# A change to a kernel

A Trainium2 kernel in Tile for eight cores. Each change is traced through the code before it is run; then its result is given, and at the end why.

## The inputs

From the reference program:

~~~python
kernel_name = 'mk_adj_preln_d1_adj_r2_b2a7dd'
_drawn_inputs = setup_float32
def setup_float32(seed: int=0):
    np.random.seed(seed)
    _w = jnp.asarray
    def _rec_inputs():
        import jax
        import jax.numpy as jnp
        _gk = jax.random.key(0)
        x = 7.22e-05 + 1 * jax.random.normal(jax.random.fold_in(_gk, 1), (4096, 512), jnp.float32)
        _a = jax.random.bernoulli(jax.random.fold_in(_gk, 2), 0.00195312, (4096, 4096))
        _a = jnp.logical_or(_a, jnp.swapaxes(_a, -1, -2))
        _a = jnp.logical_or(_a, jnp.eye(4096, dtype=bool))
        _af = _a.astype(jnp.float32)
        adj = _af
        return (x, adj)
    x, adj = _rec_inputs()
    def _L0_gnn_setup():
        import jax, jax.numpy as jnp
        import numpy as np
        N = 4096
        D = 512
        key = jax.random.key(0)
        ks = jax.random.split(key, 13)
        w_scale = 1.0 / np.sqrt(D)
        inp = {'query': jax.random.normal(ks[0], (N, D), dtype=jnp.float32), 'key': jax.random.normal(ks[1], (N, D), dtype=jnp.float32), 'value': jax.random.normal(ks[2], (N, D), dtype=jnp.float32), 'adj_matrix': jax.random.randint(ks[3], (N, N), 0, 2).astype(jnp.float32), 'Wq': jax.random.normal(ks[4], (D, D), dtype=jnp.float32) * w_scale, 'bq': jax.random.normal(ks[5], (D,), dtype=jnp.float32) * 0.01, 'Wk': jax.random.normal(ks[6], (D, D), dtype=jnp.float32) * w_scale, 'bk': jax.random.normal(ks[7], (D,), dtype=jnp.float32) * 0.01, 'Wv': jax.random.normal(ks[8], (D, D), dtype=jnp.float32) * w_scale, 'bv': jax.random.normal(ks[9], (D,), dtype=jnp.float32) * 0.01, 'Wm': jax.random.normal(ks[10], (D, D), dtype=jnp.float32) * w_scale, 'bm': jax.random.normal(ks[11], (D,), dtype=jnp.float32) * 0.01}
        return inp
    _L0_gnn_all = _L0_gnn_setup()
    _L0_gnn_in = {k: v for k, v in _L0_gnn_all.items() if k in ('key', 'value', 'Wq', 'bq', 'Wk', 'bk', 'Wv', 'bv', 'Wm', 'bm')}
    del _L0_gnn_all
    return {'x': x, 'adj': adj, 'L0_gnn_key': _L0_gnn_in['key'], 'L0_gnn_value': _L0_gnn_in['value'], 'L0_gnn_Wq': _L0_gnn_in['Wq'], 'L0_gnn_bq': _L0_gnn_in['bq'], 'L0_gnn_Wk': _L0_gnn_in['Wk'], 'L0_gnn_bk': _L0_gnn_in['bk'], 'L0_gnn_Wv': _L0_gnn_in['Wv'], 'L0_gnn_bv': _L0_gnn_in['bv'], 'L0_gnn_Wm': _L0_gnn_in['Wm'], 'L0_gnn_bm': _L0_gnn_in['bm']}
def setup_float32(seed=0):
    import zlib
    import numpy as np
    out = dict(_drawn_inputs(seed))
    spreads = {}
    factors = {'L0_gnn_bq': 64.0, 'L0_gnn_bk': 64.0, 'L0_gnn_bv': 6.089, 'L0_gnn_bm': 5.69}
    for name, (base, spread) in spreads.items():
        noise = np.random.default_rng([zlib.crc32(name.encode()), seed]).standard_normal(out[name].shape)
        drawn = base * np.exp(spread * noise) if base else spread * noise
        out[name] = jnp.asarray(drawn.astype(out[name].dtype))
    for name, factor in factors.items():
        out[name] = (out[name] * factor).astype(out[name].dtype)
    return out
def setup_inputs():
    return {k: jnp.asarray(v).astype(jnp.bfloat16) for k, v in setup_float32(0).items()}
~~~

## The kernel

This version passes the check below.

~~~python
from contextlib import ExitStack
import concourse.bass as bass
from concourse import mybir
from concourse.libnrt import PhysicalAddress, get_dma_mask_from_physical, logical_to_physical_core_id
from concourse.masks import make_identity
BF = mybir.dt.bfloat16
F32 = mybir.dt.float32
ACT = mybir.ActivationFunctionType
ALU = mybir.AluOpType
AX = mybir.AxisListType
N, D, P, R = 4096, 512, 128, 8
ROWS = N // R
NT = ROWS // P
DC = D // P
MC = N // P
OC = D // R
NEG = -1e9
SCALE = 1.0 / 64.0 / NEG
THR = 1e-5 / 1e9
EPS = 1e-5
def input_shard_spec():
    rows = ("core_a", "core_b", "hbm")
    return {"x": (rows, None), "adj": (rows, None), "L0_gnn_Wm": (rows, None), "L0_gnn_bm": (rows,)}
def kernel(tc, ins, outs):
    nc = tc.nc
    x, adj = ins["x"], ins["adj"]
    key, value = ins["L0_gnn_key"], ins["L0_gnn_value"]
    Wq, Wk, Wv, Wm = (ins["L0_gnn_W" + c] for c in "qkvm")
    bq, bk, bv, bm = (ins["L0_gnn_b" + c] for c in "qkvm")
    out = outs[0]
    groups = [list(range(R))]
    with (
        tc.sbuf_pool(name="const", bufs=1) as cp,
        tc.sbuf_pool(name="small", bufs=2) as sp,
        tc.sbuf_pool(name="hp", bufs=4) as hp,
        tc.psum_pool(name="ps_s", bufs=2) as ps_s,
        tc.psum_pool(name="ps_u", bufs=2) as ps_u,
        ExitStack() as stage,
    ):
        ps_m = stage.enter_context(tc.psum_pool(name="ps_m", bufs=2))
        xs = cp.tile([P, NT, D], BF, name="xs")
        wqk = cp.tile([P, 2, DC, D], BF, name="wqk")
        wqT, wk = wqk[:, 0], wqk[:, 1]
        wv = cp.tile([P, DC, D], BF, name="wv")
        wm = cp.tile([OC, D], BF, name="wm")
        wmT = cp.tile([P, DC, OC], BF, name="wmT")
        keyT = cp.tile([P, DC, N], BF, name="keyT")
        adjs = cp.tile([P, NT, N], BF, name="adjs")
        vals = cp.tile([P, MC, D], BF, name="vals")
        bcol = cp.tile([P, 3, DC], BF, name="bcol")
        bm_row = cp.tile([1, OC], BF, name="bm_row")
        tbs = [cp.tile([P, N], F32, name=f"tb{t}") for t in range(NT)]
        order = tc.manual_schedule(
            engines={
                mybir.EngineType.PE, mybir.EngineType.DVE, mybir.EngineType.Activation, mybir.EngineType.SP
            }
        )
        order.__enter__()
        warm = cp.tile([P, D], BF, name="warm")
        nc.vector.memset(warm[:], 0.0)
        brow = cp.tile([3 * DC, P], BF, name="brow")
        def load_x(t, n=1):
            nc.sync.dma_start(
                out=xs[:, t : t + n, :], in_=x[t * P : (t + n) * P, :].rearrange("(t p) d -> p t d", p=P)
            )
        load_x(0)
        load_x(1)
        nc.sync.dma_start_transpose(out=wqT[:], in_=Wq[:, :])
        for c in range(2):
            sl = slice(2 * c, 2 * c + 2)
            rw = slice(c * 256, c * 256 + 256)
            nc.sync.dma_start(out=wk[:, sl, :], in_=Wk[rw, :].rearrange("(c p) d -> p c d", p=P))
        for i, b in enumerate((bq, bk, bv)):
            nc.gpsimd.dma_start(out=brow[i * DC : (i + 1) * DC, :], in_=b.rearrange("(c p) -> c p", p=P))
        adj_r = adj.rearrange("(t p) m -> p t m", p=P)
        for g in range(8):
            cols = slice(g * 512, (g + 1) * 512)
            nc.sync.dma_start_transpose(out=keyT[:, :, cols], in_=key[cols, :])
            if g == 0:
                load_x(2, 2)
                nc.sync.dma_start(out=wm[:], in_=Wm[:, :])
                nc.sync.dma_start(out=bm_row[:], in_=bm[None, :])
            if g == 6:
                nc.sync.dma_start(out=wv[:], in_=Wv.rearrange("(c p) d -> p c d", p=P))
            nc.sync.dma_start(out=adjs[:, 0:2, cols], in_=adj_r[:, 0:2, cols])
        def load_adj(t, half, eng=nc.sync):
            cols = slice(half * 2048, half * 2048 + 2048)
            eng.dma_start(out=adjs[:, t, cols], in_=adj_r[:, t, cols])
        val_r = value.rearrange("(c p) d -> p c d", p=P)
        def load_value(g, eng=nc.sync, n=4):
            eng.dma_start(out=vals[:, g * 2 : g * 2 + n, :], in_=val_r[:, g * 2 : g * 2 + n, :])
        load_adj(2, 0)
        ident = cp.tile([P, P], BF, name="ident")
        make_identity(nc, ident[:])
        ones = cp.tile([1, P], BF, name="ones")
        nc.gpsimd.memset(ones[:], 1.0)
        epst = cp.tile([P, 1], F32, name="epst")
        nc.vector.memset(epst[:], EPS)
        hT = cp.tile([P, DC, ROWS], BF, name="hT")
        mv = cp.tile([P, NT, 2], F32, name="mv")
        rstd = cp.tile([P, NT], F32, name="rstd")
        def stats(t):
            st = hp.tile([P, 6], F32, name="st")
            nc.vector.bn_stats(out=st[:], in_=xs[:, t, :])
            nc.vector.bn_aggr(out=mv[:, t, :], in_=st[:])
            tt = slice(t, t + 1)
            nc.scalar.activation(out=rstd[:, tt], in_=mv[:, t, 1:2], func=ACT.Sqrt, bias=epst[:], scale=1.0)
        hs = [None] * NT
        def normalize(t):
            tt = slice(t, t + 1)
            nc.vector.reciprocal(out=rstd[:, tt], in_=rstd[:, tt])
            hs[t] = hp.tile([P, D], BF, name="h")
            nc.vector.tensor_scalar(
                out=hs[t][:], in0=xs[:, t, :], scalar1=mv[:, t, 0:1], scalar2=rstd[:, tt],
                op0=ALU.subtract, op1=ALU.mult,
            )
        def transpose_h(t):
            pt = ps_u.tile([P, DC, P], BF, name="pt", tag="pu")
            for c in range(DC):
                nc.tensor.transpose(pt[:, c, :], hs[t][:, c * P : (c + 1) * P], ident[:])
            if t < 2:
                nc.vector.tensor_scalar(
                    out=hT[:, :, t * P : (t + 1) * P], in0=pt[:], scalar1=0.0, scalar2=None, op0=ALU.max
                )
            else:
                nc.scalar.activation(out=hT[:, :, t * P : (t + 1) * P], in_=pt[:], func=ACT.Relu)
        pw = ps_u.tile([P, D], F32, name="pw", tag="pu")
        def keep_warm(n):
            for _ in range(n):
                nc.tensor.matmul(pw[:], warm[:, 0:P], warm[:], start=True, stop=True)
        qb = cp.tile([P, DC, ROWS], BF, name="qb")
        qT = cp.tile([P, DC, ROWS], BF, name="qT")
        crow = cp.tile([P, NT], F32, name="crow")
        def project_q(t):
            tt = slice(t * P, (t + 1) * P)
            pq = ps_m.tile([P, DC, P], F32, name="pq", tag="m")
            for i in range(DC):
                for c in range(DC):
                    nc.tensor.matmul(
                        pq[:, i, :], wqT[:, c, i * P : (i + 1) * P], hT[:, c, tt],
                        start=c == 0, stop=c == DC - 1,
                    )
                if t == 0 and i == 2:
                    transpose_h(1)
            nc.vector.tensor_tensor(
                out=qb[:, :, tt], in0=pq[:], in1=bcol[:, 0, :].unsqueeze(2).to_broadcast([P, DC, P]), op=ALU.add
            )
        def project_k(t):
            tt = slice(t * P, (t + 1) * P)
            pq = ps_m.tile([P, DC, P], F32, name="pk", tag="m")
            for i in range(DC):
                for c in range(DC):
                    nc.tensor.matmul(
                        pq[:, i, :], wk[:, c, i * P : (i + 1) * P], qb[:, c, tt], start=c == 0, stop=c == DC - 1
                    )
            nc.vector.tensor_scalar(
                out=qT[:, 0:2, tt], in0=pq[:, 0:2, :], scalar1=SCALE, scalar2=None, op0=ALU.mult
            )
            nc.scalar.activation(out=qT[:, 2:4, tt], in_=pq[:, 2:4, :], func=ACT.Copy, scale=SCALE)
        def row_const(t):
            tt = slice(t * P, (t + 1) * P)
            pc = ps_u.tile([P, 1], F32, name="pc", tag="pu")
            for c in range(DC):
                nc.tensor.matmul(pc[:], qb[:, c, tt], bcol[:, 1, c : c + 1], start=c == 0, stop=c == DC - 1)
            nc.vector.tensor_scalar(
                out=crow[:, t : t + 1], in0=pc[:], scalar1=SCALE, scalar2=None, op0=ALU.mult
            )
        keep_warm(8)
        stats(0)
        normalize(0)
        stats(1)
        transpose_h(0)
        pbt = ps_u.tile([P, 3 * DC], BF, name="pbt", tag="pu")
        nc.tensor.transpose(pbt[:], brow[:], ident[0 : 3 * DC, 0 : 3 * DC])
        nc.scalar.copy(out=bcol[:].rearrange("p a b -> p (a b)"), in_=pbt[:])
        normalize(1)
        project_q(0)
        project_q(1)
        project_k(0)
        stats(2)
        project_k(1)
        row_const(0)
        row_const(1)
        stats(3)
        bvb = cp.tile([P, DC, P], BF, name="bvb")
        nc.gpsimd.tensor_copy(out=bvb[:], in_=bcol[:, 2, :].unsqueeze(2).to_broadcast([P, DC, P]))
        sm = cp.tile([P, NT, 2], F32, name="sm")
        rs = cp.tile([P, NT], F32, name="rs")
        mx = cp.tile([P, NT, 4], F32, name="mx")
        MW = 1024
        def magnitude(t, g):
            cols = slice(g * MW, (g + 1) * MW)
            nc.scalar.activation(out=adjs[:, t, cols], in_=tbs[t][:, cols], func=ACT.Abs)
        def scores(t, m0, w=MW, pool=ps_s, mag=True):
            if w < MW and m0 == 0:
                head[t] = ps_s.tile([P, MW], F32, name="ps", tag="ps")
            ps = head[t][:, m0 : m0 + w] if w < MW else pool.tile([P, w], F32, name="ps", tag="ps")
            for s in range(0, w, 512):
                for c in range(DC):
                    nc.tensor.matmul(
                        ps[:, s : s + 512], qT[:, c, t * P : (t + 1) * P], keyT[:, c, m0 + s : m0 + s + 512],
                        start=c == 0, stop=c == DC - 1,
                    )
            cols = slice(m0, m0 + w)
            nc.vector.scalar_tensor_tensor(
                out=tbs[t][:, cols], in0=ps[:], scalar=crow[:, t : t + 1], in1=adjs[:, t, cols],
                op0=ALU.add, op1=ALU.mult,
            )
            if w == MW and mag:
                magnitude(t, m0 // MW)
        def flag(t, g):
            f = adjs[:, t, g * MW : (g + 1) * MW]
            nc.vector.tensor_scalar(out=f, in0=f, scalar1=THR, scalar2=None, op0=ALU.is_lt)
        def fill(t, g):
            cols = slice(g * MW, (g + 1) * MW)
            tb = tbs[t][:, cols]
            nc.vector.tensor_tensor_reduce(
                out=tb, in0=adjs[:, t, cols], in1=tb, op0=ALU.add, op1=ALU.max,
                scale=NEG, scalar=-3e38, accum_out=mx[:, t, g : g + 1],
            )
        pT = [tb[:].bitcast(BF)[:, 0:N].rearrange("p (c n) -> p c n", n=P) for tb in tbs]
        nms = [None] * NT
        def softmax_half(t, k):
            if k == 0:
                nms[t] = sp.tile([P, 1], F32, name="nm")
                nc.vector.tensor_reduce(out=nms[t][:], in_=mx[:, t, :], axis=AX.X, op=ALU.max, negate=True)
            cols = slice(k * (N // 2), (k + 1) * (N // 2))
            nc.scalar.activation(
                out=adjs[:, t, cols], in_=tbs[t][:, cols], func=ACT.Exp, bias=nms[t][:], scale=1.0,
                accum_out=sm[:, t, k : k + 1],
            )
            nc.sync.dma_start_transpose(
                out=pT[t][:, k * (MC // 2) : (k + 1) * (MC // 2), :], in_=adjs[:, t, cols]
            )
        def softmax(t):
            softmax_half(t, 0)
            softmax_half(t, 1)
        def row_scale(t):
            tt = slice(t, t + 1)
            nc.vector.tensor_tensor(out=rs[:, tt], in0=sm[:, t, 0:1], in1=sm[:, t, 1:2], op=ALU.add)
            nc.vector.reciprocal(out=rs[:, tt], in_=rs[:, tt])
        m2 = wqk[:].rearrange("p a c d -> p (a c d)")[:, 0 : R * (DC + 1) * OC].rearrange(
            "p (r c f) -> p r c f", r=R, f=OC
        )
        m2_mine = cp.tile([P, DC + 1, OC], BF, name="m2_mine")
        def combine_out():
            p2 = ps_u.tile([P, DC + 1, OC], F32, name="p2", tag="pu")
            for i in range(DC + 1):
                for c in range(DC):
                    lhsT = wv[:, c, i * P : (i + 1) * P] if i < DC else bvb[:, c, :]
                    nc.tensor.matmul(
                        p2[:, i, :], lhsT, wmT[:, c, :], start=c == 0, stop=i < DC and c == DC - 1
                    )
            nc.tensor.matmul(p2[:, DC, :], ones[:], bm_row[:], start=False, stop=True)
            nc.scalar.copy(out=m2_mine[:], in_=p2[:])
            with tc.collective(replica_groups=groups, shared_outs=[m2], sems=1) as cc:
                inc = cc.remote_dma_broadcast_einops(
                    m2.rearrange("p r c f -> p r (c f)"), m2_mine[:].rearrange("p c f -> p (c f)"),
                    remote_sem=cc.sems[0], repeat="R p f -> S p R f",
                )
                cc.wait_inc(cc.sems[0], inc, acquire=[m2])
        head = [None] * 2
        scores(0, 0, 512)
        normalize(2)
        scores(1, 0, 512)
        normalize(3)
        nc.scalar.activation(out=warm[:, 0:1], in_=epst[:], func=ACT.Exp)
        scores(0, 512, 512)
        transpose_h(2)
        scores(1, 512, 512)
        magnitude(0, 0)
        transpose_h(3)
        magnitude(1, 0)
        flag(0, 0)
        fill(0, 0)
        project_q(2)
        pwt = ps_u.tile([P, DC, OC], BF, name="pwt", tag="pu")
        for c in range(DC):
            nc.tensor.transpose(pwt[:, c, :], wm[:, c * P : (c + 1) * P], ident[0:OC, 0:OC])
        nc.scalar.copy(out=wmT[:], in_=pwt[:])
        flag(1, 0)
        project_q(3)
        scores(0, 1024)
        project_k(2)
        row_const(2)
        fill(1, 0)
        flag(0, 1)
        scores(1, 1024)
        project_k(3)
        row_const(3)
        stage.close()
        ps_x = stage.enter_context(tc.psum_pool(name="ps_x", bufs=1))
        fill(0, 1)
        flag(1, 1)
        scores(0, 2048)
        fill(1, 1)
        scores(1, 2048, pool=ps_x, mag=False)
        combine_out()
        load_adj(2, 1, nc.scalar)
        magnitude(1, 2)
        flag(0, 2)
        fill(0, 2)
        scores(0, 3072)
        load_value(0, nc.scalar)
        load_value(2, nc.scalar)
        flag(1, 2)
        flag(0, 3)
        fill(0, 3)
        softmax_half(0, 0)
        scores(1, 3072)
        load_value(4)
        load_value(6)
        load_adj(3, 0)
        softmax_half(0, 1)
        xb = tbs[0][:, N // 2 :].rearrange("p (t d) -> p t d", d=D)
        def out_bias(t):
            nc.vector.tensor_tensor(
                out=xb[:, t, :].rearrange("p (r f) -> p r f", f=OC),
                in0=xs[:, t, :].rearrange("p (r f) -> p r f", f=OC), in1=m2[:, :, DC, :], op=ALU.add,
            )
        pus = [None] * NT
        def pv(t, k):
            if k == 0:
                pus[t] = ps_u.tile([P, D], F32, name="pu", tag="pu")
            for c in range(k * 8, k * 8 + 8):
                nc.tensor.matmul(pus[t][:], pT[t][:, c, :], vals[:, c, :], start=c == 0, stop=c == MC - 1)
        us, uTs = [None] * NT, [None] * NT
        def u_evac(t):
            us[t] = sp.tile([P, D], BF, name="u")
            nc.scalar.activation(out=us[t][:], in_=pus[t][:], func=ACT.Copy, scale=rs[:, t : t + 1])
        def u_transpose(t):
            put = ps_m.tile([P, DC, P], BF, name="put", tag="m")
            for c in range(DC):
                nc.tensor.transpose(put[:, c, :], us[t][:, c * P : (c + 1) * P], ident[:])
            uTs[t] = sp.tile([P, DC, P], BF, name="uT")
            nc.vector.tensor_copy(out=uTs[t][:], in_=put[:])
        dst = out.rearrange("(r t p) f -> t p r f", r=R, t=NT)
        o = wv
        def project_out(t):
            po = ps_m.tile([P, D], F32, name="po", tag="m")
            for c in range(DC):
                nc.tensor.matmul(po[:], uTs[t][:, c, :], m2[:, :, c, :], start=c == 0, stop=c == DC - 1)
            if t == 0:
                nc.vector.tensor_tensor(out=o[:, t, :], in0=po[:], in1=xb[:, t, :], op=ALU.add)
            else:
                finish(t, po, slice(0, D))
        puT = {}
        def pvT(t, d, parts=(0, 1)):
            if 0 in parts:
                puT[t, d] = ps_u.tile([P, P], F32, name="put", tag="pu")
            pu = puT[t, d]
            for c in range(parts[0] * MC // 2, (parts[-1] + 1) * MC // 2):
                nc.tensor.matmul(
                    pu[:], vals[:, c, d * P : (d + 1) * P], pT[t][:, c, :], start=c == 0, stop=c == MC - 1
                )
            if 1 not in parts:
                return
            if d == 0:
                uTs[t] = sp.tile([P, DC, P], BF, name="uT")
            copy = nc.vector.tensor_copy if (t == 1 and d > 0) or (t == NT - 1 and d == DC - 1) else nc.scalar.copy
            copy(out=uTs[t][:, d, :], in_=pu[:])
        def finish(t, po, cols):
            nc.vector.scalar_tensor_tensor(
                out=o[:, t, cols], in0=po[:], scalar=rs[:, t : t + 1], in1=xb[:, t, cols],
                op0=ALU.mult, op1=ALU.add,
            )
        H = D // 2
        pos = [None] * 2
        def project_last(c):
            for k in range(2):
                if c == 0:
                    pos[k] = ps_s.tile([P, H], F32, name="poh", tag="ps")
                nc.tensor.matmul(
                    pos[k][:], uTs[3][:, c, :], m2[:, k * R // 2 : (k + 1) * R // 2, c, :],
                    start=c == 0, stop=c == DC - 1,
                )
                if c == DC - 1:
                    finish(3, pos[k], slice(k * H, (k + 1) * H))
        load_value(8)
        load_value(10)
        load_adj(3, 1)
        load_value(12)
        load_value(14)
        scores(2, 0, pool=ps_x)
        fill(1, 2)
        flag(1, 3)
        scores(2, 1024)
        fill(1, 3)
        softmax(1)
        row_scale(0)
        scores(2, 2048)
        scores(2, 3072, pool=ps_x)
        stage.close()
        ps_m = stage.enter_context(tc.psum_pool(name="ps_n", bufs=2))
        flag(2, 0)
        fill(2, 0)
        pv(0, 0)
        scores(3, 0)
        flag(2, 1)
        fill(2, 1)
        scores(3, 1024)
        flag(2, 2)
        fill(2, 2)
        pv(0, 1)
        flag(2, 3)
        fill(2, 3)
        softmax(2)
        scores(3, 2048)
        flag(3, 0)
        fill(3, 0)
        scores(3, 3072)
        flag(3, 1)
        fill(3, 1)
        pv(0, 2)
        pv(0, 3)
        flag(3, 2)
        fill(3, 2)
        flag(3, 3)
        fill(3, 3)
        u_evac(0)
        pvT(1, 0, (0,))
        pvT(1, 1, (0,))
        u_transpose(0)
        pvT(1, 0, (1,))
        softmax(3)
        pvT(1, 1, (1,))
        row_scale(1)
        for t in range(NT):
            out_bias(t)
        pvT(1, 2)
        pvT(1, 3)
        project_out(0)
        row_scale(2)
        pvT(2, 0)
        project_out(1)
        pvT(2, 1)
        pvT(2, 2)
        pvT(2, 3)
        row_scale(3)
        pvT(3, 0)
        project_out(2)
        pvT(3, 1)
        project_last(0)
        pvT(3, 2)
        project_last(1)
        pvT(3, 3)
        project_last(2)
        project_last(3)
        order.__exit__(None, None, None)
        every = keyT[:].rearrange("p t (r f) -> p t r f", r=R)
        pieces = [(t, slice(0, P), slice(0, D)) for t in range(NT - 1)] + [
            (NT - 1, slice(h * 64, h * 64 + 64), slice(k * H, (k + 1) * H)) for k in range(2) for h in range(2)
        ]
        with tc.collective(replica_groups=groups, shared_outs=[keyT[:]], sems=len(pieces)) as cc:
            for arm in tc.SwitchCoreId([mybir.EngineType.Pool, mybir.EngineType.SP], n=256):
                rank = arm.logical % R
                ranks = [
                    logical_to_physical_core_id(arm.logical - rank + r, arm.node_id_4 & 1, trn_type="TRN2")
                    for r in range(R)
                ]
                root = PhysicalAddress.from_phys(ranks[0])
                if rank == 0:
                    total = sum(get_dma_mask_from_physical(r, ranks[0]).bit_count() for r in ranks[1:])
                    cc.wait_entry_barrier(synchronizes=[])
                    for t in range(NT):
                        for cols in sorted({c.start: c for tt, _, c in pieces if tt == t}.items()):
                            nc.sync.dma_start(out=dst[t][:, 0, cols[1]], in_=o[:, t, cols[1]])
                        for sem, (tt, rows, cols) in zip(cc.sems, pieces):
                            if tt == t:
                                cc.wait_inc(sem, total, acquire=[every[rows, t, 1:, cols]])
                                nc.sync.dma_start(out=dst[t][rows, 1:, cols], in_=every[rows, t, 1:, cols])
                    continue
                for sem, (t, rows, cols) in zip(cc.sems, pieces):
                    cc.remote_dma(
                        every[rows, t, rank, cols], o[rows, t, cols], remote_sem=sem, pid=root.pnc,
                        routing_id=root.rid, dma_engine_mask=get_dma_mask_from_physical(ranks[rank], ranks[0]),
                    )
~~~

## The check

Each version is built for the chip and then run in the instruction-level simulator with its race detector on. The run must end, and the outputs must be finite and agree with the reference within bounds. A version can fail by a data race, a semaphore race, a deadlock, NaN or inf, wrong values, a read of memory that it has not written, or a refusal by the build. The simulator fills memory that was never written with NaN and refuses most reads of bytes that still belong to an earlier tile. Tile gives a tile its slot at its first write; tiles of one tag take their slots in the order in which the code first writes them, while other ready work may be reordered; a deadlock over slots is found when the kernel is built.

## Change 1, to the kernel above

~~~diff
--- before.py
+++ after.py
@@ -96,6 +96,7 @@
         nc.gpsimd.memset(ones[:], 1.0)
         epst = cp.tile([P, 1], F32, name="epst")
         nc.vector.memset(epst[:], EPS)
+        expt = cp.tile([P, 1], F32, name="expt")
         hT = cp.tile([P, DC, ROWS], BF, name="hT")
         mv = cp.tile([P, NT, 2], F32, name="mv")
         rstd = cp.tile([P, NT], F32, name="rstd")
@@ -104,11 +105,12 @@
             nc.vector.bn_stats(out=st[:], in_=xs[:, t, :])
             nc.vector.bn_aggr(out=mv[:, t, :], in_=st[:])
             tt = slice(t, t + 1)
-            nc.scalar.activation(out=rstd[:, tt], in_=mv[:, t, 1:2], func=ACT.Sqrt, bias=epst[:], scale=1.0)
+            nc.gpsimd.tensor_scalar(
+                out=rstd[:, tt], in0=mv[:, t, 1:2], scalar1=EPS, scalar2=-0.5, op0=ALU.add, op1=ALU.pow
+            )
         hs = [None] * NT
         def normalize(t):
             tt = slice(t, t + 1)
-            nc.vector.reciprocal(out=rstd[:, tt], in_=rstd[:, tt])
             hs[t] = hp.tile([P, D], BF, name="h")
             nc.vector.tensor_scalar(
                 out=hs[t][:], in0=xs[:, t, :], scalar1=mv[:, t, 0:1], scalar2=rstd[:, tt],
@@ -165,6 +167,7 @@
             nc.vector.tensor_scalar(
                 out=crow[:, t : t + 1], in0=pc[:], scalar1=SCALE, scalar2=None, op0=ALU.mult
             )
+        nc.scalar.activation(out=expt[:], in_=epst[:], func=ACT.Exp)
         keep_warm(8)
         stats(0)
         normalize(0)
@@ -264,7 +267,6 @@
         normalize(2)
         scores(1, 0, 512)
         normalize(3)
-        nc.scalar.activation(out=warm[:, 0:1], in_=epst[:], func=ACT.Exp)
         scores(0, 512, 512)
         transpose_h(2)
         scores(1, 512, 512)
@@ -347,7 +349,8 @@
         puT = {}
         def pvT(t, d, parts=(0, 1)):
             if 0 in parts:
-                puT[t, d] = ps_u.tile([P, P], F32, name="put", tag="pu")
+                pool, tag = (ps_m, "m") if (t, d) == (1, 1) else (ps_u, "pu")
+                puT[t, d] = pool.tile([P, P], F32, name="put", tag=tag)
             pu = puT[t, d]
             for c in range(parts[0] * MC // 2, (parts[-1] + 1) * MC // 2):
                 nc.tensor.matmul(
~~~

### Trace

1. The hunks in order.
   - A new tile `expt` [128,1] F32 in pool `const`.
   - `stats` swaps the ScalarE Sqrt for `nc.gpsimd.tensor_scalar` with add then pow (-0.5), writing `rstd[:, tt]`.
   - `normalize` loses its VectorE reciprocal.
   - An Exp ACTIVATE into `expt` is placed before `keep_warm(8)`.
   - The Exp into `warm[:, 0:1]` is removed.
   - In `pvT`, the tile for (1,1) moves from `ps_u` tag "pu" to `ps_m` tag "m".

2. `expt` space. It adds 4 bytes per partition, perhaps padded. Bytes per partition of the large tiles:
   - xs 4096, wqk 8192, wv 4096, wm 1024, wmT 512, keyT 32768, adjs 32768, vals 32768, tbs 4×16384=65536: sum 181760.
   - warm 1024, brow 256, ident 256, ones 256, hT 4096, qb 4096, qT 4096, bvb 1024, m2_mine 640: 15744, giving 197504.
   - Small pool: tags nm, u, uT with two buffers each: 2×(4+1024+1024)=4104. hp: st 4×24, h 4×1024=4192. Sum 205800.
   - Remaining: bcol 24, bm_row 128, epst 4, mv 32, rstd 16, crow 16, sm 32, rs 16, mx 64, expt 4: 336, giving 206136.
   - The usable space is about 208 KiB, so about 6,700 bytes remain. Padding of small tiles to 32 bytes adds under 400. It fits.

3. Is the pow on GpSimd legal? Both operands `mv` and `rstd` lie in SBUF, so the PSUM ban is not touched. The immediates are fp32. The values are (var+1e-5)^-0.5 with var near 1, hence positive and finite. The Trainium skill does not say which ALU ops GpSimd takes; nothing printed forbids it, and tensor_scalar with pow is an ordinary ALU form. The value equals the reciprocal of the square root computed before.

4. Order of `rstd`. Writer `nc.gpsimd.tensor_scalar`; reader VectorE `scalar2=rstd[:, tt]`. Tile tracks the RAW and emits the semaphore. Pool is absent from `manual_schedule`'s engine set, yet `nc.gpsimd.tensor_copy` into `bvb` already sits within it, consumed by PE. Could Pool's own order produce a cycle? Ahead of `combine_out` in the code, Pool holds brow DMAs, make_identity, memset of ones, four stats ops and the bvb copy. Stats needs only VectorE's `bn_aggr`, and bvb needs bcol from ScalarE. `stats(0)` precedes `normalize(0)` on VectorE. The bvb copy is traced after stats(3); if the scheduler puts it earlier it waits for `pbt`, which needs brow and ident, not normalize(2). No cycle closes.

5. The shared port pair: a GpSimd op reading SBUF can be blocked by a VectorE op, but only for that instruction. This costs time only.

6. Exp into `expt`. It reads `epst`, memset by VectorE earlier in program order, so the input is written. `expt` is never read. Exp of 1e-5 is finite. The old write of `warm[:, 0:1]` had no value consumer after `keep_warm(8)`, since `keep_warm` is called once. Removing it also removes a WAR wait on the matmuls, which protected nothing else. Table sets: Relu, Copy and Abs are filler functions; Sqrt no longer appears anywhere, and loads are inserted by the compiler anyway.

7. The removed reciprocal also wrote `rstd` in place; the only other reader is `normalize`. No stale reader remains.

8. `pvT(1,1)`'s slot. At this point `ps_m` is the pool `ps_n`, bufs 2, since `ps_m = stage.enter_context(... "ps_n" ...)` rebinds the enclosing variable before the call. Banks: ps_s has [P,1024] F32, two banks ×2 = 4; ps_u 2; ps_n 2: total 8. A [P,P] F32 tile is 512 bytes and fits one bank.

9. Tag "m" first-write order: pvT(1,1) first half takes slot 0; `u_transpose(0)` `put` takes slot 1; then `po` of `project_out(0)`, project_out(1) and project_out(2) each needs one of the two slots free. Slot 0 is freed by pvT(1,1)'s copy to `uTs[1]`, issued well before `project_out(0)`. PE order: both pvT halves precede it. No wait points forward.

10. Tag "pu": previously pus[0], (1,0), (1,1), (1,2)... Now pus[0], (1,0), (1,2), (1,3). (1,0) needs the slot of `p2`, evacuated long ago by `combine_out`. (1,2) takes pus[0]'s slot, freed by `u_evac(0)`, which is issued earlier on ScalarE. (1,3) takes (1,0)'s slot, freed by its ScalarE copy.

11. Does `u_evac(0)` have its input? `rs[:,0]` comes from `row_scale(0)`, earlier on VectorE. `uTs[1]` is assigned in pvT(1,0) second part, before (1,1) second part reads it. The "uT" order is uTs[0] in `u_transpose(0)`, then uTs[1].

12. Are accumulation groups mixed in a bank? (1,0) and (1,1) are open together across `u_transpose(0)`, in ps_u and ps_n. Their banks differ, and `put`'s transpose clears only its own slot's bank, slot 1. The partial sums survive.

13. Nothing found is certain or likely to fail. The riskiest new access is the GpSimd pow write of `rstd`, closed by Tile's dependency to `scalar2=rstd[:, tt]`; the residual doubt is build acceptance of pow there. A pass is forecast.

Verdict before the run: it passes the check (chance of passing: 83 in 100).

### Result

The version was refused by the build.

~~~text
AssertionError: tensor_scalar on nc.gpsimd: op0=add and op1=pow must each be one of bypass, add, subtract, mult, max, min, is_equal, is_gt, is_ge, is_le, is_lt, the Pool engine's TENSOR_SCALAR op set (neuron-cc: NCC_IXCG966 "Instruction engine check failed (Pool)"; a bit-vector op pair is a Vector-engine-only form there, NCC_IBIR766). not_equal and the bit-vector ops run on nc.vector.tensor_scalar; divide, pow, mod and abs_max on neither engine's tensor_scalar
~~~

## Why change 1 failed

Another version passed the same check. Against the failing version:

~~~diff
--- before.py
+++ after.py
@@ -100,14 +100,15 @@
         hT = cp.tile([P, DC, ROWS], BF, name="hT")
         mv = cp.tile([P, NT, 2], F32, name="mv")
         rstd = cp.tile([P, NT], F32, name="rstd")
+        mhalf = cp.tile([P, 1], F32, name="mhalf")
+        nc.gpsimd.memset(mhalf[:], -0.5)
         def stats(t):
             st = hp.tile([P, 6], F32, name="st")
             nc.vector.bn_stats(out=st[:], in_=xs[:, t, :])
             nc.vector.bn_aggr(out=mv[:, t, :], in_=st[:])
             tt = slice(t, t + 1)
-            nc.gpsimd.tensor_scalar(
-                out=rstd[:, tt], in0=mv[:, t, 1:2], scalar1=EPS, scalar2=-0.5, op0=ALU.add, op1=ALU.pow
-            )
+            nc.vector.tensor_scalar(out=mv[:, t, 1:2], in0=mv[:, t, 1:2], scalar1=EPS, scalar2=None, op0=ALU.add)
+            nc.gpsimd.tensor_tensor(out=rstd[:, tt], in0=mv[:, t, 1:2], in1=mhalf[:], op=ALU.pow)
         hs = [None] * NT
         def normalize(t):
             tt = slice(t, t + 1)
~~~

The build stops at the line that change 1 put into `stats`: `nc.gpsimd.tensor_scalar(out=rstd[:, tt], ..., scalar1=EPS, scalar2=-0.5, op0=ALU.add, op1=ALU.pow)`. The message requires both ops of a `tensor_scalar` on `nc.gpsimd` to come from a fixed list. `op0=ALU.add` is in it and `op1=ALU.pow` is not, so an assertion fires at the first such instruction, from `stats(0)`. Shapes, dtypes and synchronisation play no part. The message adds that pow is taken by neither engine's `tensor_scalar`, so moving the same instruction to `nc.vector` would not have helped.

The deciding rule comes from the message.

The repair splits the work. `nc.vector.tensor_scalar` adds `EPS` in place in `mv[:, t, 1:2]`, with the op add alone. Then `nc.gpsimd.tensor_tensor` raises that to `mhalf`, a [128,1] tile filled with -0.5 by `nc.gpsimd.memset`, with `op=ALU.pow`. That is a different instruction form, accepted by the check since the version passed, and it computes the same (var + EPS)^-0.5. The refused form is gone, so the fault is cured and the check is not merely silenced. Of the statistics, `normalize` reads only `mv[:, t, 0:1]` and `rstd`, so the in-place add disturbs no later reader.

On a chip. The build refuses this version, so no program exists and nothing reaches a chip.

The trace in hindsight. Step 3 went wrong. It says that "nothing printed forbids it, and tensor_scalar with pow is an ordinary ALU form". The second half was assumed: the printed passing kernel has no pow anywhere and no `nc.gpsimd.tensor_scalar`. Its `tensor_scalar` calls are all on `nc.vector`, with subtract, mult, max and is_lt. The only compute written for Pool there is `memset`, `tensor_copy` and what `make_identity` issues. The new engine, form and op pair thus had no precedent on the page, and absence of a rule was taken as permission. Step 13 named "build acceptance of pow" as a residual doubt but gave it little weight. The exact op list is not printed before the message.

Step 2 holds: its listed tiles do sum to 15744 and 336 bytes, and the total of 206136 fits in about 208 KiB. Steps 8 to 12 on the `pvT` move agree with the passing version, which keeps it.

To carry over. When a change moves arithmetic to Pool with an ALU op that the passing kernel never used in that instruction form, check that the form on that engine takes the op. Absence of a stated ban does not settle it, and here pow is refused in `tensor_scalar` yet was accepted in `tensor_tensor` on Pool.
